# A change to a kernel

A Trainium2 kernel in raw Bass. Each change is traced through the code before it is run; then its result is given, and at the end why.

## The inputs

From the reference program:

~~~python
kernel_name = 'mk_sandwich_d2_jaxref_r8_7d4318'
~~~

The reference program's inputs, by name, type and shape:

~~~text
L0_attn_hidden_states: float32 [4, 256, 512]
L0_attn_W_in: float32 [2048, 512]
L0_attn_conv_w: float32 [1024, 4]
L0_attn_conv_b: float32 [1024]
L0_attn_W_x: float32 [64, 1024]
L0_attn_W_dt: float32 [1024, 32]
L0_attn_b_dt: float32 [1024]
L0_attn_A_log: float32 [1024, 16]
L0_attn_D: float32 [1024]
L0_attn_W_out: float32 [512, 1024]
L0_ffn_gate_w: int32 [1376, 512]
L0_ffn_gate_s: float32 [1376]
L0_ffn_up_w: int32 [1376, 512]
L0_ffn_up_s: float32 [1376]
L0_ffn_down_w: int32 [512, 1376]
L0_ffn_down_s: float32 [512]
L1_attn_Wq: float32 [4096, 512]
L1_attn_Wkr: float32 [512, 512]
L1_attn_Wdk: float32 [512, 512]
L1_attn_Wupk: float32 [512, 512]
L1_attn_Wupv: float32 [1024, 512]
L1_attn_Wo: float32 [512, 4096]
L1_ffn_w1: float32 [1792, 512]
L1_ffn_mean_w1: float32 [1792, 512]
L1_ffn_w2: float32 [512, 1792]
L1_ffn_mean_w2: float32 [512, 1792]
L1_ffn_w3: float32 [1792, 512]
L1_ffn_mean_w3: float32 [1792, 512]
~~~

## The kernel

This version passes the check below. Parts that the changes do not touch are left out, as marked.

~~~python
import numpy as np
import concourse.bass as bass
from concourse import mybir
F32 = mybir.dt.float32
F32R = mybir.dt.float32r
I32 = mybir.dt.int32
ALU = mybir.AluOpType
ACT = mybir.ActivationFunctionType
AX_X = mybir.AxisListType.X
P = 128
BATCH, SEQ, DM = 4, 256, 512
TOK = BATCH * SEQ
TT = TOK // P
KM = DM // P
HALF = 512
D_IN, N_ST, K_CONV, RANK = 1024, 16, 4, 32
KI = D_IN // P
NX = RANK + 2 * N_ST
F0 = 11
F1 = 14
FF0, FF1 = 1376, 1792
HEADS, GROUPS, HD = 32, 8, 128
HPG = HEADS // GROUPS
QT = SEQ // P
ROPE_HALF = 32
RMS_EPS, LN_EPS = 1e-6, 1e-5
N_DIFF = FF1 * DM
DIFF_COLS = N_DIFF // P
NEG = -1.0e30
C_ID, C_COS, C_SIN = 0, P, P + SEQ
C_COSK, C_SINK, C_MASK, C_END = P + 2 * SEQ, P + 3 * SEQ, P + 4 * SEQ, 2 * P + 4 * SEQ
V_CW = 0
V_CB = V_CW + KI * K_CONV
V_BDT = V_CB + KI
V_AL = V_BDT + KI
V_D = V_AL + BATCH * KI * N_ST
V_END = V_D + BATCH * KI
N_SUMS = 8
KB = 1024
class Places:
    def __init__(self, nc, tag, start, end):
        self.nc, self.tag, self.at, self.end = nc, tag, start, end
    def __call__(self, name, shape, dt=F32):
        size = int(np.prod(shape[1:])) * 4
        t = self.nc.alloc_sbuf_tensor_at(f"{self.tag}_{name}", list(shape), dt, offset=self.at)
        self.at += (size + 31) // 32 * 32
        assert self.at <= self.end, (self.tag, name, self.at - self.end)
        return t
class Stretches:
    def __init__(self, nc, *stretches):
        self.places = [Places(nc, f"stretch{i}", a, b) for i, (a, b) in enumerate(stretches)]
    def __call__(self, name, shape, dt=F32):
        size = int(np.prod(shape[1:])) * 4
        for p in self.places:
            if p.at + size <= p.end:
                return p(name, shape, dt)
        raise ValueError(f"no room for {name}")
class Signals:
    def __init__(self, nc):
        self.nc, self.held = nc, []
    def __call__(self, name):
        self.held.append(self.nc.alloc_semaphore(name))
        return self.held[-1]
    def close(self):
        self.nc.clear_and_free_semaphores(self.held)
        self.nc.all_engine_barrier()
def at_least(eng, sem, value):
    if isinstance(value, int) and value <= 0:
        return
    eng.wait_ge(sem, value)
def paired_steps(eng, n, step, head=3, tail=0):
    pairs = (n - max(2, tail) - head) // 2
    for i in range(head):
        step(i, i % 2)
    if pairs > 0:
        with eng.Fori(0, pairs) as j:
            step(j * 2 + head, 1)
            step(j * 2 + head + 1, 0)
    for i in range(head + 2 * max(pairs, 0), n):
        step(i, i % 2)
def exists(i, n):
    return not isinstance(i, int) or 0 <= i < n
def f32(ap):
    return ap.bitcast(F32)
def by_batch(ap):
    return ap.rearrange("p (b t) -> p b t", b=BATCH)
def cols(i, width):
    return bass.ds(i * width, width)
# ... lines 89 to 93 left out
        @block.sync
        def _(sp):
            xv = x_in.rearrange("(t p) c -> p t c", p=P)
            sp.dma_start(M.x[:, 0:1, :], xv[:, 0:1, :]).then_inc(loaded, 16)
            sp.wait_ge(loaded, 32)
        @block.scalar
        def _(act):
            act.dma_start(M.const[:, 0:P], consts[:, 0:P]).then_inc(loaded, 16)
        @block.gpsimd
        def _(pool):
            nc.gpsimd.memset(M.half[:, :], -0.5).then_inc(made, 1)
            nc.gpsimd.memset(M.ones[:, :], 1.0).then_inc(made, 1)
            pool.wait_ge(made, 2)
    signals.close()
def finish_phase(nc, tag, M, place, K, hidden=None, gate=None, w_raw=None, acc=None,
                 out_scale=None, last_out=None, norm_only=False, ahead=(), x_loads=()):
    signals = Signals(nc)
    sem = lambda n: signals(f"{tag}_{n}")
    proj = hidden is not None
    split_w, split_wl = sem("w_hi"), sem("w_lo")
    gated, h_hi, h_lo = sem("hidden_gated"), sem("hidden_hi"), sem("hidden_lo")
    y_ready, scaled = sem("y_ready"), sem("y_scaled")
    y_stats, y_moments, y_var, y_rstd, y_normed = (sem("y_stats"), sem("y_moments"), sem("y_var"),
                                                   sem("y_rstd"), sem("y_normed"))
    x_new, x_stats, x_moments, x_var, x_rstd, xn_ready = (sem("x_new"), sem("x_stats"), sem("x_moments"),
                                                          sem("x_var"), sem("x_rstd"), sem("xn_ready"))
    ahead_in, x_in = sem("ahead_in"), [sem(f"x_in{i}") for i in range(len(x_loads))]
    transposed, x_hi, x_lo, stored = sem("transposed"), sem("x_hi"), sem("x_lo"), sem("stored")
    if proj:
        wh = place("wh", [P, K, DM], F32R)
        wl = place("wl", [P, K, DM], F32R)
        hh = [place(f"hh{i}", [P, K, P], F32R) for i in range(2)]
        hl = [place(f"hl{i}", [P, K, P], F32R) for i in range(2)]
        hg = [place(f"hg{i}", [P, K, P]) for i in range(2)] if gate is not None else None
    small = place("small", [P, 2, 32])
    tmp = place("tmp", [P, DM])
    xn = [place(f"xn{i}", [P, DM]) for i in range(2)]
    ident = M.const[:, C_ID:C_ID + P]
    ps_y = [M.ps[:, i, :] for i in range(2)]
    ps_t = [M.ps[:, 2 + i, :] for i in range(2)]
    store = last_out is not None
    lag = 1 if norm_only else 2
    def y_of(t, s):
        if not proj:
            return acc[:, bass.ds(t, 1), :].rearrange("p a c -> p (a c)")
        return tmp[:, :] if out_scale is not None else ps_y[s]
    def x_of(t):
        return M.x[:, t, :]
    with nc.Block() as block:
        @block.sync
        def _(sp):
            for i, (_, dst, src) in enumerate(x_loads):
                sp.dma_start(dst, src).then_inc(x_in[i], 16)
            for dst, src in ahead:
                sp.dma_start(dst, src).then_inc(ahead_in, 16)
            for t in range(TT if store else 0):
                sp.wait_ge(x_new, t + 1)
                sp.dma_start(last_out[t * P:(t + 1) * P, :], M.x[:, t, :]).then_inc(stored, 16)
            if store:
                sp.wait_ge(stored, 16 * TT)
            if ahead:
                sp.wait_ge(ahead_in, 16 * len(ahead))
        @block.tensor
        def _(pe):
            def transposes(t, s):
                at_least(pe, xn_ready, t + 1)
                at_least(pe, x_lo, t - 1)
                for c in range(KM):
                    mm = nc.tensor.transpose(ps_t[s][:, c * P:(c + 1) * P], xn[s][:, c * P:(c + 1) * P], ident)
                mm.then_inc(transposed, 1)
            def step(t, s):
                if proj and t < TT:
                    at_least(pe, h_hi, t + 1)
                    at_least(pe, h_lo, t + 1)
                    at_least(pe, scaled if out_scale is not None else y_normed, t - 1)
                    for k in range(K):
                        if isinstance(t, int) and t == 0:
                            pe.wait_ge(split_w, k + 1)
                            pe.wait_ge(split_wl, k + 1)
                        nc.tensor.matmul(ps_y[s], hh[s][:, k, :], wh[:, k, :], start=(k == 0), stop=False)
                        nc.tensor.matmul(ps_y[s], hh[s][:, k, :], wl[:, k, :], start=False, stop=False)
                        mm = nc.tensor.matmul(ps_y[s], hl[s][:, k, :], wh[:, k, :], start=False, stop=(k == K - 1))
                    mm.then_inc(y_ready, 1)
                if not store and t >= lag:
                    transposes(t - lag, (t - lag) % 2)
            for t in range(TT + (0 if store else lag)):
                step(t, t % 2)
        @block.scalar
        def _(act):
            def hidden_hi(t, s):
                at_least(act, y_ready, t - 1)
                src = hidden(t, s)
                if gate is not None:
                    at_least(act, gated, t + 1)
                    src = hg[s][:, :, :]
                nc.scalar.activation(hh[s][:, :, :], src, ACT.Copy).then_inc(h_hi, 1)
            def x_high(t, s):
                at_least(act, transposed, t + 1)
                nc.scalar.activation(M.xh[:, :, cols(t, P)], ps_t[s].rearrange("p (c q) -> p c q", c=KM), ACT.Copy).then_inc(x_hi, 1)
            def step(t, s):
                if proj and t + 1 < TT:
                    hidden_hi(t + 1, 1 - s)
                if not store and t > lag:
                    x_high(t - lag - 1, (t - lag - 1) % 2)
            if proj:
                hidden_hi(0, 0)
                for k in range(K):
                    nc.scalar.activation(wh[:, k, :], w_raw[:, k, :], ACT.Copy).then_inc(split_w, 1)
            for t in range(TT + (0 if store else lag + 1)):
                step(t, t % 2)
        @block.gpsimd
        def _(pool):
            def gating(t, s):
                if gate is not None and t < TT:
                    at_least(pool, h_lo, t - 1)
                    nc.gpsimd.tensor_tensor(hg[s][:, :, :], hidden(t, s), gate(t, s),
                                            ALU.mult).then_inc(gated, 1)
            def hidden_low(t, s):
                src = hidden(t, s) if gate is None else hg[s][:, :, :]
                at_least(pool, y_ready, t - 1)
                at_least(pool, h_hi, t + 1)
                nc.gpsimd.tensor_tensor(hl[s][:, :, :], src, f32(hh[s][:, :, :]), ALU.subtract).then_inc(h_lo, 1)
            def rstd(var, done, out, t, s, col):
                at_least(pool, var, t + 1)
                nc.gpsimd.tensor_tensor(small[:, s, out:out + 1], small[:, s, col:col + 1], M.half[:, :],
                                        ALU.pow).then_inc(done, 1)
            to_new = 0 if proj or norm_only else 1
            def step(t, s):
                if not norm_only and t < TT:
                    rstd(y_var, y_rstd, 9, t, s, 8)
                if proj and t + 2 < TT:
                    hidden_low(t + 2, s)
                if not store and 0 <= t - to_new < TT:
                    rstd(x_var, x_rstd, 25, t - to_new, (t - to_new) % 2, 24)
                if proj:
                    gating(t + 3, 1 - s)
            if proj:
                gating(0, 0)
                gating(1, 1)
                hidden_low(0, 0)
                hidden_low(1, 1)
                gating(2, 0)
            for t in range(TT + to_new):
                step(t, t % 2)
        @block.vector
        def _(dve):
            def x_norm(t, s):
                at_least(dve, x_rstd, t + 1)
                at_least(dve, transposed, t - 1)
                nc.vector.tensor_scalar(xn[s][:, :], x_of(t), small[:, s, 22:23], small[:, s, 25:26],
                                        ALU.subtract, ALU.mult).then_inc(xn_ready, 1)
            def x_low(t, s):
                dve.wait_ge(x_hi, t + 1)
                nc.vector.tensor_tensor(M.xl[:, :, cols(t, P)], ps_t[s].rearrange("p (c q) -> p c q", c=KM),
                                        f32(M.xh[:, :, cols(t, P)]), ALU.subtract).then_inc(x_lo, 1)
            def y_moments_of(t, s):
                if proj:
                    at_least(dve, y_ready, t + 1)
                y = y_of(t, s)
                if out_scale is not None:
                    at_least(dve, x_new, t)
                    nc.vector.tensor_tensor(y, ps_y[s], out_scale[:, :], ALU.mult).then_inc(scaled, 1)
                    at_least(dve, scaled, t + 1)
                nc.vector.bn_stats(small[:, s, 0:6], y).then_inc(y_stats, 1)
                at_least(dve, y_stats, t + 1)
                nc.vector.bn_aggr(small[:, s, 6:8], small[:, s, 0:6]).then_inc(y_moments, 1)
                at_least(dve, y_moments, t + 1)
                nc.vector.tensor_scalar(small[:, s, 8:9], small[:, s, 7:8], LN_EPS, None, ALU.add).then_inc(y_var, 1)
            def residual(t, s):
                at_least(dve, y_rstd, t + 1)
                at_least(dve, x_new, t)
                nc.vector.tensor_scalar(tmp[:, :], y_of(t, s), small[:, s, 6:7], small[:, s, 9:10],
                                        ALU.subtract, ALU.mult).then_inc(y_normed, 1)
                at_least(dve, y_normed, t + 1)
                nc.vector.tensor_tensor(x_of(t), x_of(t), tmp[:, :], ALU.add).then_inc(x_new, 1)
            def x_moments_of(t, s):
                if not norm_only:
                    at_least(dve, x_new, t + 1)
                for i, (first, _, _) in enumerate(x_loads):
                    if first == t:
                        dve.wait_ge(x_in[i], 16)
                nc.vector.bn_stats(small[:, s, 16:22], x_of(t)).then_inc(x_stats, 1)
                at_least(dve, x_stats, t + 1)
                at_least(dve, xn_ready, t - 1)
                nc.vector.bn_aggr(small[:, s, 22:24], small[:, s, 16:22]).then_inc(x_moments, 1)
                at_least(dve, x_moments, t + 1)
                nc.vector.tensor_scalar(small[:, s, 24:25], small[:, s, 23:24], LN_EPS, None, ALU.add).then_inc(x_var, 1)
            to_new = 0 if proj or norm_only else 1
            to_norm, to_low = to_new + 1, lag + 1
            def step(t):
                if not norm_only and t < TT:
                    y_moments_of(t, t % 2)
                if not (store or norm_only) and 0 <= t - to_norm < TT:
                    x_norm(t - to_norm, (t - to_norm) % 2)
                if 0 <= t - to_new < TT:
                    if not norm_only:
                        residual(t - to_new, (t - to_new) % 2)
                    if not store:
                        x_moments_of(t - to_new, (t - to_new) % 2)
                if norm_only and 0 <= t - to_norm < TT:
                    x_norm(t - to_norm, (t - to_norm) % 2)
                if not store and 0 <= t - to_low < TT:
                    x_low(t - to_low, (t - to_low) % 2)
            if proj:
                for k in range(K):
                    dve.wait_ge(split_w, k + 1)
                    nc.vector.tensor_tensor(wl[:, k, :], w_raw[:, k, :], f32(wh[:, k, :]), ALU.subtract).then_inc(split_wl, 1)
            for t in range(TT + max(to_norm, to_low)):
                step(t)
    signals.close()
def widen_phase(nc, tag, M, place, F, kind, raw_dram, base_dram=None, hidden=None,
                x_conv=None, gate=None, scales=None, coeff=None, second=None, diff=None, raw=None, base=None, ahead=()):
    signals = Signals(nc)
    sem = lambda n: signals(f"{tag}_{n}")
    raw_in, ahead_in = [sem("raw_in0"), sem("raw_in1")], sem("ahead_in")
    w_diff, w_sign, w_full, w_hi, w_lo = (sem("w_diff"), sem("w_sign"), sem("w_full"),
                                                  sem("w_hi"), sem("w_lo"))
    prod, first_done, second_done = sem("products"), sem("first_done"), sem("second_done")
    tap = sem("tap")
    d_in, d_sub, d_abs = [sem("diff_in0"), sem("diff_in1")], sem("diff_sub"), sem("diff_abs")
    WC = 2 * KM * P
    RC = WC + DM if kind == "diff" else WC
    wh = [place(f"wh{i}", [P, 2, KM, P], F32R) for i in range(2)]
    wl = [place(f"wl{i}", [P, 2, KM, P], F32R) for i in range(2)]
    mid = [place(f"mid{i}", [P, TOK]) for i in range(2 if kind != "diff" else 1)]
    if kind == "diff":
        full = [place(f"full{i}", [P, RC]) for i in range(2)]
    if diff is not None:
        DC = DIFF_COLS // N_SUMS
        dw = [place(f"dw{i}", [P, 3, DC]) for i in range(2)]
        dm = [place(f"dm{i}", [P, 3, DC]) for i in range(2)]
        tail = F - N_SUMS + 1
    else:
        tail = 0
    flat = lambda t: t[:, :, :, :].rearrange("p a k o -> p (a k o)")
    ps = [[M.ps[:, 4 * s + 2 * a:4 * s + 2 * a + 2, :].rearrange("p a c -> p (a c)") for a in range(2)] for s in range(2)]
    with nc.Block() as block:
        @block.sync
        def _(sp):
            def step(f, s):
                at_least(sp, w_full if kind == "diff" else w_lo, f - 1)
                if not (isinstance(f, int) and f < 2):
                    sp.dma_start(raw[s][:, :], raw_dram[:, cols(f, RC)]).then_inc(raw_in[s], 16)
                    if kind == "diff":
                        sp.dma_start(base[s][:, :], base_dram[:, cols(f, RC)]).then_inc(raw_in[s], 16)
                if diff is not None and exists(f, N_SUMS):
                    at_least(sp, d_abs, f * 3 - 3)
                    for a, (w, m) in enumerate(diff["pairs"]):
                        sp.dma_start(dw[s][:, a, :], w[:, cols(f, DC)]).then_inc(d_in[s], 16)
                        sp.dma_start(dm[s][:, a, :], m[:, cols(f, DC)]).then_inc(d_in[s], 16)
            paired_steps(sp, F, step, tail=tail)
            for dst, src in ahead:
                sp.dma_start(dst, src).then_inc(ahead_in, 16)
# ... lines 347 to 351 left out
        def _(pe):
            def step(f, s):
                at_least(pe, w_hi, f + 1)
                at_least(pe, w_lo, f + 1)
                at_least(pe, first_done, f - 1)
                at_least(pe, second_done, f - 1)
                for a in range(2):
                    for k in range(KM):
                        for w, x in ((wh, M.xh), (wh, M.xl), (wl, M.xh)):
                            for h in range(2):
                                mm = nc.tensor.matmul(ps[s][a][:, h * HALF:(h + 1) * HALF], w[s][:, a, k, :],
                                                      x[:, k, h * HALF:(h + 1) * HALF],
                                                      start=(k == 0 and w is wh and x is M.xh),
                                                      stop=(k == KM - 1 and w is wl))
                    mm.then_inc(prod, 1)
            paired_steps(pe, F, step)
        @block.scalar
        def _(act):
            def prepare(f, s):
                if kind == "diff":
                    at_least(act, w_diff, f + 1)
                    nc.scalar.activation(full[s][:, :], full[s][:, :], ACT.Sign).then_inc(w_sign, 1)
                    at_least(act, w_full, f + 1)
                    src = full[s][:, 0:WC]
                else:
                    at_least(act, raw_in[s], (f - s) * 8)
                    src = raw[s][:, 0:WC]
                at_least(act, prod, 2 * (f - 1))
                nc.scalar.activation(flat(wh[s]), src, ACT.Copy).then_inc(w_hi, 1)
            def differences(f, s):
                for a in range(3):
                    at_least(act, d_sub, 3 * f + a + 1)
                    nc.scalar.activation(dw[s][:, a, :], dw[s][:, a, :], ACT.Abs,
                                         accum_out=diff["sums"][:, a, bass.ds(f, 1)]).then_inc(d_abs, 1)
            def step(f, s):
                if exists(f + 1, F):
                    prepare(f + 1, 1 - s)
                if diff is not None and exists(f, N_SUMS):
                    differences(f, s)
                if kind == "ssm":
                    at_least(act, prod, 2 * f + 1)
                    at_least(act, first_done, f - 1)
                    nc.scalar.activation(mid[s][:, :], ps[s][0], ACT.Identity, bias=M.vec[:, bass.ds(f + V_CB, 1)],
                                         scale=M.vec[:, bass.ds(f * K_CONV + V_CW + K_CONV - 1, 1)]).then_inc(tap, 1)
                    at_least(act, prod, 2 * f + 2)
                    nc.scalar.activation(gate[:, :, cols(f, SEQ)], by_batch(ps[s][1]),
                                         ACT.Silu).then_inc(second_done, 1)
                    at_least(act, tap, 4 * f + 4)
                    nc.scalar.activation(x_conv[:, :, cols(f, SEQ)], by_batch(mid[s][:, :]),
                                         ACT.Silu).then_inc(first_done, 1)
                else:
                    m = mid[s % len(mid)]
                    at_least(act, prod, 2 * f + 1)
                    at_least(act, second_done, f - len(mid) + 1)
                    sc = scales[0][:, bass.ds(f, 1)] if kind == "int" else 1.0
                    nc.scalar.activation(m[:, :], ps[s][0], ACT.Silu, scale=sc).then_inc(first_done, 1)
            prepare(0, 0)
            paired_steps(act, F, step, tail=tail)
        @block.gpsimd
        def _(pool):
            def lows(f, s):
                if kind == "diff":
                    at_least(pool, w_full, f + 1)
                at_least(pool, w_hi, f + 1)
                src = full[s][:, 0:WC] if kind == "diff" else raw[s][:, 0:WC]
                nc.gpsimd.tensor_tensor(flat(wl[s]), src, f32(flat(wh[s])), ALU.subtract).then_inc(w_lo, 1)
            def difference(f, s):
                at_least(pool, raw_in[s], (f - s) * 16)
                at_least(pool, w_lo, f - 1)
                nc.gpsimd.tensor_tensor(full[s][:, :], raw[s][:, :], base[s][:, :], ALU.subtract).then_inc(w_diff, 1)
            def step(f, s):
                if kind != "int":
                    lows(f, s)
                if kind == "diff" and exists(f + 2, F):
                    difference(f + 2, s)
                if diff is not None and exists(f, N_SUMS):
                    at_least(pool, d_in[s], (f - s) * 48 + 96)
                    for a in range(3):
                        nc.gpsimd.tensor_tensor(dw[s][:, a, :], dw[s][:, a, :], dm[s][:, a, :], ALU.subtract).then_inc(d_sub, 1)
# ... lines 431 to 436 left out
        def _(dve):
            def int_lows(f, s):
                at_least(dve, w_hi, f + 1)
                nc.vector.tensor_tensor(flat(wl[s]), raw[s][:, :], f32(flat(wh[s])), ALU.subtract).then_inc(w_lo, 1)
            def whole(f, s):
                at_least(dve, w_sign, f + 1)
                for a, lo, hi in ((0, 0, WC // 2), (1, WC // 2, WC), (2, WC, RC)):
                    src = full[s][:, lo:hi]
                    dst = second[0][:, bass.ds(f, 1), :].rearrange("p a c -> p (a c)") if a == 2 else src
                    ins = nc.vector.scalar_tensor_tensor(dst, src, coeff[:, a:a + 1], base[s][:, lo:hi], ALU.mult, ALU.add)
                ins.then_inc(w_full, 1)
            def step(f, s):
                if kind == "int" and exists(f + 1, F):
                    int_lows(f + 1, 1 - s)
                if kind == "diff" and exists(f + 1, F):
                    whole(f + 1, 1 - s)
                if kind == "ssm":
                    m = mid[s][:, :].rearrange("p (b t) -> p b t", b=BATCH)
                    src = ps[s][0].rearrange("p (b t) -> p b t", b=BATCH)
                    for j in range(1, K_CONV):
                        at_least(dve, tap, 4 * f + j)
                        nc.vector.scalar_tensor_tensor(m[:, :, j:SEQ], src[:, :, 0:SEQ - j],
                                                       M.vec[:, bass.ds(f * K_CONV + V_CW + K_CONV - 1 - j, 1)],
                                                       m[:, :, j:SEQ], ALU.mult, ALU.add).then_inc(tap, 1)
                else:
                    at_least(dve, prod, 2 * f + 2)
                    at_least(dve, first_done, f + 1)
                    sc = scales[1][:, bass.ds(f, 1)] if kind == "int" else 1.0
                    nc.vector.scalar_tensor_tensor(hidden[:, bass.ds(f, 1), :].rearrange("p a c -> p (a c)"), ps[s][1],
                                                   sc, mid[s % len(mid)][:, :], ALU.mult, ALU.mult).then_inc(second_done, 1)
            if kind == "diff":
                whole(0, 0)
# ... lines 469 to 474 left out
def ssm_parameters(nc, M, place, x_conv, dt, bc_dram, wx, wdt, block_mean, bm, cm):
    signals = Signals(nc)
    sem = lambda n: signals(f"par_{n}")
# ... lines 478 to 490 left out
    with nc.Block() as block:
        @block.sync
        def _(sp):
            sp.wait_ge(normed, 2)
            for b in range(BATCH):
                sp.dma_start(bc_dram[b, :, :], ssm[RANK:NX, b * SEQ:(b + 1) * SEQ]).then_inc(stored, 16)
            sp.wait_ge(stored, 16 * BATCH)
            sp.dma_start(bm[:, :, :], bc_dram[0:1, 0:N_ST, :].broadcast_to((P, N_ST, SEQ))).then_inc(loaded, 16)
            sp.dma_start(cm[:, :, :], bc_dram[0:1, N_ST:2 * N_ST, :].broadcast_to((P, N_ST, SEQ))).then_inc(loaded, 16)
            sp.wait_ge(loaded, 32)
        @block.tensor
        def _(pe):
            def mean(h):
                pe.wait_ge(squared, h + 1)
                nc.tensor.matmul(ps_m[:, h * HALF:(h + 1) * HALF], block_mean[:, :],
                                 sq[:, h * HALF:(h + 1) * HALF], start=True, stop=True).then_inc(mean_ready, 1)
# ... lines 507 to 525 left out
        def _(act):
# ... lines 527 to 534 left out
            for f in range(KI):
                act.wait_ge(pre, f + 1)
                nc.scalar.activation(log1p[:, f * TOK:(f + 1) * TOK], ps_dt[f % 2], ACT.Abs,
                                     bias=M.vec[:, V_BDT + f:V_BDT + f + 1]).then_inc(magnitude, 1)
                act.wait_ge(magnitude, f + 1)
                nc.scalar.activation(log1p[:, f * TOK:(f + 1) * TOK], log1p[:, f * TOK:(f + 1) * TOK],
                                     ACT.Exp, scale=-1.0).then_inc(exped, 1)
            for f in range(KI):
                act.wait_ge(exped, f + 1)
                nc.scalar.activation(log1p[:, f * TOK:(f + 1) * TOK], log1p[:, f * TOK:(f + 1) * TOK],
                                     ACT.Ln, bias=1.0).then_inc(logged, 1)
        @block.vector
        def _(dve):
            nc.vector.memset(ssm[NX:P, :], 0.0).then_inc(pad_zero, 1)
            dve.wait_ge(a_exp, 1)
            nc.vector.tensor_scalar(M.vec[:, V_AL:V_D], M.vec[:, V_AL:V_D], -1.0, None, ALU.mult).then_inc(a_done, 1)
            for h in range(2):
                half = slice(h * HALF, (h + 1) * HALF)
                dve.wait_ge(mean_ready, h + 1)
                nc.vector.tensor_scalar(sq[:, half], ps_m[:, half], RMS_EPS, None, ALU.add).then_inc(eps_added, 1)
                dve.wait_ge(rooted, h + 1)
                nc.vector.reciprocal(sq[:, half], sq[:, half]).then_inc(inverse, 1)
                dve.wait_ge(inverse, h + 1)
                dve.wait_ge(kept, h + 1)
                nc.vector.tensor_tensor(ssm[0:NX, half], raw[:, half], sq[:, half], ALU.mult).then_inc(normed, 1)
            for f in range(KI):
                dve.wait_ge(magnitude, f + 1)
                bias = M.vec[:, V_BDT + f:V_BDT + f + 1]
                nc.vector.tensor_scalar(dt[:, :, f * SEQ:(f + 1) * SEQ], by_batch(ps_dt[f % 2]), bias, 0.0,
                                        ALU.add, ALU.max).then_inc(positive, 1)
            for f in range(KI):
                dve.wait_ge(logged, f + 1)
                dve.wait_ge(positive, f + 1)
                part = dt[:, :, f * SEQ:(f + 1) * SEQ]
                nc.vector.tensor_tensor(part, part, by_batch(log1p[:, f * TOK:(f + 1) * TOK]), ALU.add).then_inc(dt_done, 1)
    signals.close()
def scan_phase(nc, M, place, x_conv, dt, bc_dram, bm, cm, w_next, w_next_dram):
    signals = Signals(nc)
    sem = lambda n: signals(f"scan_{n}")
    NH, PIECES = N_ST // 2, 8
    NP = N_ST // PIECES
    W = NH * SEQ
    SLOTS = 4
# ... lines 578 to 587 left out
    ps_y = [M.ps[:, i, 0:SEQ] for i in range(2)]
    flat_x = x_conv[:, :, :].rearrange("p b c -> p (b c)")
    flat_dt = dt[:, :, :].rearrange("p b c -> p (b c)")
    def pairs(eng, body):
        body(0, 0)
        with eng.Fori(1, KI // 2) as j:
            body(0, j)
        with eng.Fori(1, BATCH) as b:
            with eng.Fori(0, KI // 2) as j:
                body(b, j)
    with nc.Block() as block:
        @block.sync
        def _(sp):
            def load(b):
                for h in range(2):
                    at_least(sp, inflow_in, b * 2 * KI - 1 + h)
                    sp.dma_start(bm[:, h * NH:(h + 1) * NH, :],
                                 bc_dram[bass.ds(b, 1), h * NH:(h + 1) * NH, :].broadcast_to((P, NH, SEQ))).then_inc(b_in[h], 16)
                for h in range(2):
                    at_least(sp, weighted, b * PIECES * KI - 4 + 4 * h)
                    sp.dma_start(cm[:, h * NH:(h + 1) * NH, :],
                                 bc_dram[bass.ds(b, 1), N_ST + h * NH:N_ST + (h + 1) * NH, :].broadcast_to((P, NH, SEQ))).then_inc(c_in[h], 16)
# ... lines 610 to 614 left out
        def _(pool):
            pool.sem_inc(slots_free, SLOTS)
            def body(b, j):
                for r in range(2):
                    s = b * KI + j * 2 + r
                    at_least(pool, inflow_in, s * 2 - 2)
                    nc.gpsimd.tensor_tensor(u[r][:, :], flat_dt[:, cols(s, SEQ)], flat_x[:, cols(s, SEQ)],
                                            ALU.mult).then_inc(u_ready, 1)
                    pool.wait_ge(u_ready, s + 1)
                    for h in range(2):
                        at_least(pool, b_in[h], b * 16)
                        pool.wait_ge(slots_free, s * 2 + h + 1)
                        nc.gpsimd.tensor_tensor(slot[2 * r + h].rearrange("p (n t) -> p n t", n=NH),
                                                bm[:, h * NH:(h + 1) * NH, :],
                                                u[r][:, :].rearrange("p (a t) -> p a t", a=1).broadcast_to((P, NH, SEQ)),
                                                ALU.mult).then_inc(inflow_in, 1)
            pairs(pool, body)
        @block.scalar
        def _(act):
            act.wait_ge(heads_zero, 2)
            def finish(s, r):
                nc.scalar.activation(flat_x[:, cols(s, SEQ)], ps_y[r], ACT.Copy).then_inc(finished, 1)
            def body(b, j):
                for r in range(2):
                    s = b * KI + j * 2 + r
                    nc.scalar.activation(xd[r][:, :], flat_x[:, cols(s, SEQ)], ACT.Identity,
                                         scale=M.vec[:, bass.ds(s + V_D, 1)]).then_inc(skip_ready, 1)
                    for c in range(PIECES):
                        last = c == 4 and not (isinstance(s, int) and s == 0)
# ... lines 644 to 656 left out
        def _(dve):
            def part(r, c):
                return slot[2 * r + c // 4][:, (c % 4) * NP * SEQ:(c % 4 + 1) * NP * SEQ]
            def weigh(b, s, r, c):
                dve.wait_ge(scanned, s * PIECES + c + 1)
                if c % 4 == 0:
                    at_least(dve, c_in[c // 4], b * 16)
                nc.vector.tensor_tensor(part(r, c), state[c % 4], cm[:, c * NP:(c + 1) * NP, :].rearrange("p n t -> p (n t)"),
                                        ALU.mult).then_inc(weighted, 1)
            def body(b, j):
                for r in range(2):
                    s = b * KI + j * 2 + r
                    for c in range(PIECES):
# ... lines 670 to 672 left out
                        at_least(dve, weighted, s * PIECES + c - 3)
                        nc.vector.tensor_tensor_scan(state[c % 4], decay[c % 2], part(r, c), 0.0, ALU.mult, ALU.add).then_inc(scanned, 1)
                        if c > 0:
                            weigh(b, s, r, c - 1)
# ... lines 677 to 702 left out
def key_value_phase(nc, M, place, spare, raw, K, V, ch, cl, w_kv, w_v, wq_raw, wqh, wql, wq):
    signals = Signals(nc)
    sem = lambda n: signals(f"kv_{n}")
    R = ROPE_HALF
    NF, VC = 3 * KM, GROUPS * HD
    BUFS = 4
# ... lines 709 to 712 left out
    RING = 3
# ... lines 714 to 728 left out
    def weight(it):
        kind, i = items[it]
        if kind == "step":
            return raw[it % RING][:, 0:KM * P], wh[i % RING][:, :], wl[i % RING][:, :]
        return raw[it % RING][:, :], vwh[:, i, :], vwl[:, i, :]
    with nc.Block() as block:
        @block.sync
        def _(sp):
            for it, (kind, i) in enumerate(items):
                if it < RING:
                    continue
                sp.wait_ge(w_lo, it - RING + 1)
                src, dst = (w_kv[:, i * KM * P:(i + 1) * KM * P], raw[it % RING][:, 0:KM * P]) if kind == "step" else (w_v[:, i, :], raw[it % RING][:, :])
                sp.dma_start(dst, src).then_inc(raw_in[it % RING], 16)
            sp.wait_ge(w_lo, len(items))
            sp.wait_ge(prod, NF)
            sp.dma_start(wq_raw[:, :], wq[:, 0:KM * HPG * HD]).then_inc(q_in, 16)
            sp.wait_ge(q_in, 16)
# ... lines 747 to 793 left out
            def high(it):
                kind, i = items[it]
                at_least(act, raw_in[it % RING], it // RING * 16)
                if kind == "step":
                    at_least(act, prod, i - RING + 1)
                src, hi, _ = weight(it)
                nc.scalar.activation(hi, src, ACT.Copy).then_inc(w_hi, 1)
# ... lines 801 to 829 left out
        def _(pool):
            def low(it):
                pool.wait_ge(w_hi, it + 1)
                src, hi, lo = weight(it)
                nc.gpsimd.tensor_tensor(lo, src, f32(hi), ALU.subtract).then_inc(w_lo, 1)
            done = 0
            for f in range(NF):
# ... lines 837 to 839 left out
                if kinds[f] == "rotated":
                    j = (f - KM) // 2
                    pool.wait_ge(turned_done, 4 * j + 4)
                    nc.gpsimd.tensor_tensor(by_batch(turned[j % 2][:, :]), by_batch(turned[j % 2][:, :]), table(C_SINK),
                                            ALU.mult).then_inc(sine_done, 1)
            pool.wait_ge(q_hi, 1)
            nc.gpsimd.tensor_tensor(wql[:, :, :].rearrange("p k o -> p (k o)"), wq_raw[:, :],
                                    f32(wqh[:, :, :].rearrange("p k o -> p (k o)")), ALU.subtract).then_inc(q_lo, 1)
        @block.vector
        def _(dve):
            def add_turned(j):
                dve.wait_ge(cosine_done, j + 1)
                dve.wait_ge(sine_done, j + 1)
                for q in range(4):
                    rows, to = slice(q * R, (q + 1) * R), (q % 2) * 2 * R
                    nc.vector.tensor_tensor(K[to:to + R, 2 * j + q // 2, :], direct[j % 2][rows, :], turned[j % 2][rows, :],
                                            ALU.add).then_inc(rotated, 1)
            nc.vector.tensor_reduce(M.row_sums[:, :], M.diff_sums[:, :, :], AX_X, ALU.add).then_inc(rows, 1)
            dve.wait_ge(total, 1)
            nc.vector.tensor_scalar(M.coeff[:, :], M.ps[:, 7, 0:3], 1.0 / N_DIFF, None, ALU.mult).then_inc(coeff_done, 1)
            for f in range(NF):
                src = ps[f % BUFS]
# ... lines 862 to 864 left out
                elif kinds[f] == "rotated":
                    j = (f - KM) // 2
                    dve.wait_ge(turned_done, 4 * j + 4)
                    at_least(dve, rotated, 4 * (j - 1))
                    nc.vector.tensor_tensor(by_batch(direct[j % 2][:, :]), by_batch(src), table(C_COSK), ALU.mult).then_inc(cosine_done, 1)
                else:
                    j = (f - KM) // 2
# ... lines 872 to 877 left out
def attention_phase(nc, M, place, raw, wqh, wql, K, V, acc, wq, wo):
    signals = Signals(nc)
    sem = lambda n: signals(f"att_{n}")
    U = GROUPS * BATCH
    SCALE = float(HD) ** -0.5
# ... lines 883 to 890 left out
    QC = HPG * HD
# ... lines 892 to 903 left out
    X = [M.ps[:, 5 + i, :] for i in range(3)]
# ... lines 905 to 907 left out
    def groups(eng, body):
        for b in range(BATCH):
            body(0, b)
        with eng.Fori(1, GROUPS - 1) as g:
            for b in range(BATCH):
                body(g, b)
        for b in range(BATCH):
            body(GROUPS - 1, b)
    def more(g, b):
        return not (isinstance(g, int) and g == GROUPS - 1 and b == BATCH - 1)
    def after(g, b):
        return (g, b + 1) if b < BATCH - 1 else (g + 1, 0)
    with nc.Block() as block:
        @block.sync
        def _(sp):
            def load(g):
                if not isinstance(g, int):
                    sp.wait_ge(wo_lo, g)
                    sp.dma_start(raw[:, :], wq[:, cols(g, KM * QC)]).then_inc(raw_in, 16)
                at_least(sp, wq_lo, g)
                sp.dma_start(raw[:, :], wo[:, cols(g, HPG * DM)]).then_inc(raw_in, 16)
            load(0)
            with sp.Fori(1, GROUPS) as g:
                load(g)
# ... lines 932 to 947 left out
            def scores(g, b):
                v = g * BATCH + b
                pe.wait_ge(q_done, v + 1)
                at_least(pe, exped, v)
                keys = K[:, bass.ds(g, 1), :].rearrange("p a t -> p (a t)")
                for h in range(HPG):
                    nc.tensor.matmul(s0[:, h, :], q[:, h, 0:P], keys[:, b * SEQ:b * SEQ + P], start=True, stop=True)
                for h in range(HPG):
                    mm = nc.tensor.matmul(s1[:, h, :], q[:, h, P:SEQ], keys[:, b * SEQ:(b + 1) * SEQ], start=True, stop=True)
                mm.then_inc(scored, 1)
# ... lines 958 to 988 left out
            def body(g, b):
                if more(g, b):
                    queries(*after(g, b))
                if b > 0:
                    output(g, b - 1)
                elif not (isinstance(g, int) and g == 0):
                    output(g - 1, BATCH - 1)
                attend(g, b)
                if more(g, b):
                    scores(*after(g, b))
# ... lines 999 to 1004 left out
            def turn(g, b):
                v = g * BATCH + b
                act.wait_ge(q_prod, v + 1)
                at_least(act, q_done, v)
                nc.scalar.activation(turned[0:64, :], ps_q[64:128, :], ACT.Copy)
                nc.scalar.activation(turned[64:128, :], ps_q[0:64, :], ACT.Copy).then_inc(q_turned, 1)
            def exps(g, b):
                v = g * BATCH + b
                act.wait_ge(neg_max, v + 1)
                at_least(act, flipped, v * 3)
                at_least(act, inverse, v)
                for h in range(HPG):
                    nc.scalar.activation(pa[:, h, :], s0[:, h, :], ACT.Exp, bias=nm[:, h:h + 1], scale=SCALE,
                                         accum_out=sums[:, h:h + 1])
                for h in range(HPG):
                    ins = nc.scalar.activation(pb[:, h, :], s1[:, h, :], ACT.Exp, bias=nm[:, 4 + h:5 + h], scale=SCALE,
                                               accum_out=sums[:, 4 + h:5 + h])
                ins.then_inc(exped, 1)
            def query_weights(g):
                at_least(act, raw_in, g * 32)
                at_least(act, q_prod, g * BATCH)
                nc.scalar.activation(flat(wqh), raw[:, :], ACT.Copy).then_inc(wq_hi, 1)
            def output_weights(g):
                act.wait_ge(raw_in, g * 32 + 16)
                at_least(act, o_prod, g * BATCH * QT)
                nc.scalar.activation(flat(woh), raw[:, :], ACT.Copy).then_inc(wo_hi, 1)
# ... lines 1031 to 1053 left out
        def _(pool):
            def sine(g, b):
                v = g * BATCH + b
                pool.wait_ge(q_turned, v + 1)
                nc.gpsimd.tensor_tensor(heads(turned[:, :]), heads(turned[:, :]), over_heads(C_SIN, SEQ), ALU.mult).then_inc(q_sine, 1)
            def query_weights(g):
                pool.wait_ge(wq_hi, g)
                nc.gpsimd.tensor_tensor(flat(wql), raw[:, :], f32(flat(wqh)), ALU.subtract).then_inc(wq_lo, 1)
            def output_weights(g):
                pool.wait_ge(wo_hi, g + 1)
                nc.gpsimd.tensor_tensor(flat(wol), raw[:, :], f32(flat(woh)), ALU.subtract).then_inc(wo_lo, 1)
            def body(g, b):
                if more(g, b):
                    sine(*after(g, b))
                if b == 2 and not (isinstance(g, int) and g == GROUPS - 1):
                    query_weights(g + 1)
                if b == 0:
                    output_weights(g)
# ... lines 1072 to 1074 left out
        def _(dve):
            def cosine(g, b):
                v = g * BATCH + b
                dve.wait_ge(q_turned, v + 1)
                nc.vector.tensor_tensor(heads(direct[:, :]), heads(ps_q), over_heads(C_COS, SEQ), ALU.mult).then_inc(q_cosine, 1)
            def rotate(g, b):
                v = g * BATCH + b
                dve.wait_ge(q_cosine, v + 1)
                dve.wait_ge(q_sine, v + 1)
                at_least(dve, scored, v)
                nc.vector.tensor_tensor(flat(q), direct[:, :], turned[:, :], ALU.add).then_inc(q_done, 1)
            def maxima(g, b):
                v = g * BATCH + b
                dve.wait_ge(scored, v + 1)
                nc.vector.tensor_tensor(s0, s0, over_heads(C_MASK, P), ALU.add).then_inc(masked, 1)
                nc.vector.tensor_tensor(s1[:, :, P:SEQ], s1[:, :, P:SEQ], over_heads(C_MASK, P), ALU.add).then_inc(masked, 1)
                dve.wait_ge(masked, v * 2 + 2)
                at_least(dve, exped, v)
                nc.vector.tensor_reduce(mx[:, 0:4], s0, AX_X, ALU.max).then_inc(maxed, 1)
                nc.vector.tensor_reduce(mx[:, 4:8], s1, AX_X, ALU.max).then_inc(maxed, 1)
                dve.wait_ge(maxed, v * 2 + 2)
                nc.vector.tensor_scalar(nm[:, :], mx[:, :], -SCALE, None, ALU.mult).then_inc(neg_max, 1)
            def probabilities(g, b):
                v = g * BATCH + b
                dve.wait_ge(exped, v + 1)
                at_least(dve, normed, v)
                nc.vector.reciprocal(inv[:, :], sums[:, :]).then_inc(inverse, 1)
                dve.wait_ge(inverse, v + 1)
                for h in range(HPG):
                    nc.vector.tensor_scalar(pa[:, h, :], pa[:, h, :], inv[:, h:h + 1], None, ALU.mult)
                for h in range(HPG):
                    ins = nc.vector.tensor_scalar(pb[:, h, :], pb[:, h, :], inv[:, 4 + h:5 + h], None, ALU.mult)
                ins.then_inc(normed, 1)
            def accumulate(v, b):
                for t in range(QT):
                    dve.wait_ge(o_prod, v * QT + t + 1)
                    nc.vector.tensor_tensor(acc[:, QT * b + t, :], X[t], acc[:, QT * b + t, :], ALU.add).then_inc(added, 1)
            def body(g, b):
                v = g * BATCH + b
# ... lines 1114 to 1138 left out
def program(nc, D, out, stop_after=None, taps=None):
    M = type("Memory", (), {})()
    M.ps = nc.alloc_psum_tensor("psum", [P, 8, HALF], F32)
# ... lines 1142 to 1177 left out
    RC = (2 * KM * P + DM)
# ... lines 1179 to 1181 left out
    def step_weights(buffers, dram, width):
        return [(b[:, 0:width], dram[:, i * width:(i + 1) * width]) for i, b in enumerate(buffers)]
# ... lines 1184 to 1217 left out
    K, V = att("k", [P, GROUPS, TOK]), att("v", [P, TT, GROUPS * HD])
# ... lines 1219 to 1253 left out
def stationary(w, tiles=None):
    o, i = w.shape
    return w.reshape(o // P, P, i // P, P).transpose(3, 0, 2, 1)
def rows_padded(w, n):
    return np.concatenate([w, np.zeros((n - w.shape[0],) + w.shape[1:], w.dtype)])
def contraction_major(w):
    o, i = w.shape
    return np.ascontiguousarray(w.T.reshape(i // P, P, o).transpose(1, 0, 2))
def lay_out(a):
# ... lines 1263 to 1265 left out
    L = {"x": a["L0_attn_hidden_states"].reshape(TOK, DM), "const": c, "block_mean": m}
# ... lines 1267 to 1293 left out
def kernel(**inputs):
    import concourse.bacc as bacc
    from concourse.bass_utils import run_bass_kernel_spmd
    nc = bacc.Bacc("TRN2", target_bir_lowering=False, num_devices=1)
    arrays = lay_out({n: np.asarray(v) for n, v in inputs.items()})
    D = {n: nc.dram_tensor(f"in_{n}", v.shape, mybir.dt.from_np(v.dtype), kind="ExternalInput").ap() for n, v in arrays.items()}
    D["bc"] = nc.dram_tensor("bc_rows", (BATCH, 2 * N_ST, SEQ), F32).ap()
    out = nc.dram_tensor("out", (TOK, DM), F32, kind="ExternalOutput").ap()
    program(nc, D, out)
    r = run_bass_kernel_spmd(nc, [{f"in_{n}": v for n, v in arrays.items()}], core_ids=[0])
    return r.results[0]["out"].reshape(BATCH, SEQ, DM)
~~~

## The check

Each version is built for the chip and then run in the instruction-level simulator with its race detector on. The run must end, and the outputs must be finite and agree with the reference within bounds. A version can fail by a data race, a semaphore race, a deadlock, NaN or inf, wrong values, a read of memory that it has not written, or a refusal by the build. The simulator fills memory that was never written with NaN and refuses most reads of bytes that still belong to an earlier tile.

## Change 1, to the kernel above

~~~diff
--- before.py
+++ after.py
@@ -115,6 +115,7 @@
     y_ready, scaled = sem("y_ready"), sem("y_scaled")
     y_stats, y_moments, y_var, y_rstd, y_normed = (sem("y_stats"), sem("y_moments"), sem("y_var"),
                                                    sem("y_rstd"), sem("y_normed"))
+    y_shift, x_shift = sem("y_shift"), sem("x_shift")
     x_new, x_stats, x_moments, x_var, x_rstd, xn_ready = (sem("x_new"), sem("x_stats"), sem("x_moments"),
                                                           sem("x_var"), sem("x_rstd"), sem("xn_ready"))
     ahead_in, x_in = sem("ahead_in"), [sem(f"x_in{i}") for i in range(len(x_loads))]
@@ -136,7 +137,7 @@
     def y_of(t, s):
         if not proj:
             return acc[:, bass.ds(t, 1), :].rearrange("p a c -> p (a c)")
-        return tmp[:, :] if out_scale is not None else ps_y[s]
+        return ps_y[s]
     def x_of(t):
         return M.x[:, t, :]
     with nc.Block() as block:
@@ -165,7 +166,7 @@
                 if proj and t < TT:
                     at_least(pe, h_hi, t + 1)
                     at_least(pe, h_lo, t + 1)
-                    at_least(pe, scaled if out_scale is not None else y_normed, t - 1)
+                    at_least(pe, x_new, t - 1)
                     for k in range(K):
                         if isinstance(t, int) and t == 0:
                             pe.wait_ge(split_w, k + 1)
@@ -190,9 +191,22 @@
             def x_high(t, s):
                 at_least(act, transposed, t + 1)
                 nc.scalar.activation(M.xh[:, :, cols(t, P)], ps_t[s].rearrange("p (c q) -> p c q", c=KM), ACT.Copy).then_inc(x_hi, 1)
+            def y_norm(t, s):
+                act.wait_ge(y_shift, t + 1)
+                nc.scalar.activation(ps_y[s], ps_y[s], ACT.Identity, scale=small[:, s, 9:10],
+                                     bias=small[:, s, 10:11]).then_inc(y_normed, 1)
+            def x_norm(t, s):
+                act.wait_ge(x_shift, t + 1)
+                at_least(act, transposed, t - 1)
+                nc.scalar.activation(xn[s][:, :], x_of(t), ACT.Identity, scale=small[:, s, 25:26],
+                                     bias=small[:, s, 26:27]).then_inc(xn_ready, 1)
             def step(t, s):
                 if proj and t + 1 < TT:
                     hidden_hi(t + 1, 1 - s)
+                if proj and not store and 0 <= t - 1 < TT:
+                    x_norm(t - 1, 1 - s)
+                if proj and t < TT:
+                    y_norm(t, s)
                 if not store and t > lag:
                     x_high(t - lag - 1, (t - lag - 1) % 2)
             if proj:
@@ -251,7 +265,6 @@
                     at_least(dve, y_ready, t + 1)
                 y = y_of(t, s)
                 if out_scale is not None:
-                    at_least(dve, x_new, t)
                     nc.vector.tensor_tensor(y, ps_y[s], out_scale[:, :], ALU.mult).then_inc(scaled, 1)
                     at_least(dve, scaled, t + 1)
                 nc.vector.bn_stats(small[:, s, 0:6], y).then_inc(y_stats, 1)
@@ -259,6 +272,19 @@
                 nc.vector.bn_aggr(small[:, s, 6:8], small[:, s, 0:6]).then_inc(y_moments, 1)
                 at_least(dve, y_moments, t + 1)
                 nc.vector.tensor_scalar(small[:, s, 8:9], small[:, s, 7:8], LN_EPS, None, ALU.add).then_inc(y_var, 1)
+            def y_shift_of(t, s):
+                at_least(dve, y_rstd, t + 1)
+                at_least(dve, y_normed, t - 1)
+                nc.vector.tensor_scalar(small[:, s, 10:11], small[:, s, 6:7], -1.0, small[:, s, 9:10],
+                                        ALU.mult, ALU.mult).then_inc(y_shift, 1)
+            def x_shift_of(t, s):
+                at_least(dve, x_rstd, t + 1)
+                at_least(dve, xn_ready, t - 1)
+                nc.vector.tensor_scalar(small[:, s, 26:27], small[:, s, 22:23], -1.0, small[:, s, 25:26],
+                                        ALU.mult, ALU.mult).then_inc(x_shift, 1)
+            def add_y(t, s):
+                at_least(dve, y_normed, t + 1)
+                nc.vector.tensor_tensor(x_of(t), ps_y[s], x_of(t), ALU.add).then_inc(x_new, 1)
             def residual(t, s):
                 at_least(dve, y_rstd, t + 1)
                 at_least(dve, x_new, t)
@@ -280,6 +306,18 @@
                 nc.vector.tensor_scalar(small[:, s, 24:25], small[:, s, 23:24], LN_EPS, None, ALU.add).then_inc(x_var, 1)
             to_new = 0 if proj or norm_only else 1
             to_norm, to_low = to_new + 1, lag + 1
+            def step_proj(t):
+                if t < TT:
+                    y_moments_of(t, t % 2)
+                if not store and 0 <= t - to_low < TT:
+                    x_low(t - to_low, (t - to_low) % 2)
+                if not store and 0 <= t - 1 < TT:
+                    x_shift_of(t - 1, (t - 1) % 2)
+                if t < TT:
+                    y_shift_of(t, t % 2)
+                    add_y(t, t % 2)
+                    if not store:
+                        x_moments_of(t, t % 2)
             def step(t):
                 if not norm_only and t < TT:
                     y_moments_of(t, t % 2)
@@ -299,7 +337,10 @@
                     dve.wait_ge(split_w, k + 1)
                     nc.vector.tensor_tensor(wl[:, k, :], w_raw[:, k, :], f32(wh[:, k, :]), ALU.subtract).then_inc(split_wl, 1)
             for t in range(TT + max(to_norm, to_low)):
-                step(t)
+                if proj:
+                    step_proj(t)
+                else:
+                    step(t)
     signals.close()
 def widen_phase(nc, tag, M, place, F, kind, raw_dram, base_dram=None, hidden=None,
                 x_conv=None, gate=None, scales=None, coeff=None, second=None, diff=None, raw=None, base=None, ahead=()):
~~~

### Trace

**Step 1. The hunks in order.**
- Two semaphores, `y_shift` and `x_shift`, are added in `finish_phase`.
- `y_of` with `proj` now always gives `ps_y[s]` (PSUM bank 0 or 1), where `tmp` used to hold the scaled case.
- PE's gate before it reuses `ps_y[s]` moves from `scaled`/`y_normed` to `x_new`, value t - 1.
- ACT gains `y_norm` (in place on `ps_y[s]`, reading `small` columns 9 and 10) and `x_norm` (writes `xn[s]`, reading columns 25 and 26). Both are placed in ACT's `step` ahead of `x_high`.
- `y_moments_of` loses `at_least(dve, x_new, t)`.
- DVE gains `y_shift_of` (column 10), `x_shift_of` (column 26) and `add_y`.
- DVE gains `step_proj`, used in place of `step` when `proj`.

**Step 2. Semaphores and columns.** `small` is `[P, 2, 32]`, so columns 10 and 26 fit, and neither overlaps 0:10 or 16:26. Both semaphores come through `sem(...)`, so `signals.close()` clears them. No SBUF is added.

**Step 3. Is bank reuse by PE ordered?** PE at t=2 writes bank 0 after `x_new` reaches 1. That increment comes from `add_y(0)`, which waited for `y_normed >= 1`. The matmul's overwrite therefore follows the scaling, the statistics, the ACT rewrite and the DVE read of tile 0. At t=7 the wait is for 6, which is tile 5 in the same bank 1. Closed by `at_least(pe, x_new, t - 1)`.

**Step 4. Do ACT and DVE meet in one bank?** `y_norm(t)` waits for `y_shift` at t+1. DVE issues that after `bn_aggr` has waited for `y_stats`, so the bank's statistics read is complete. DVE next touches the bank in `add_y(t)`, after `y_normed >= t + 1`. PE meanwhile works in the other bank. No collision follows.

**Step 5. Operand rules.** ACT reads and writes fp32 in PSUM, which the Trainium skill's PSUM page allows. `add_y` has one PSUM tensor input and one SBUF input, within the one-PSUM-input rule. The shift instructions take one immediate and one `[P, 1]` fp32 scalar, also legal on VectorE.

**Step 6. Are the small columns ordered?** Pool writes column 9 for t=2 after `y_var >= 3`. DVE reaches that after `add_y(1)` waited for `y_normed >= 2`, so `y_norm(0)` has finished reading. Column 10 at t=2 waits for `y_normed >= 1`. Column 25 at t=2 follows `x_moments_of(2)`, which waits for `xn_ready >= 1`; column 26 waits for the same value. The first reads are also fed: `x_norm(0)` waits for `x_shift >= 1`, which follows `x_rstd >= 1`, which follows `x_var`, which follows `x_new >= 1`.

**Step 7. Does the removed `x_new` wait expose anything?** It guarded `tmp` against the previous `residual`. The projected path no longer writes `tmp`, so the guard has no remaining object there.

**Step 8. Trips 0 to 2 with `proj` and not `store`.** Here `lag = 2`, `to_new = 0` and `to_low = lag + 1 = 3`.
- t=0. DVE does `y_moments_of(0)`, `y_shift_of(0)`, then waits in `add_y(0)`. ACT does `hidden_hi(1)`, then `y_norm(0)`, which frees `add_y(0)` and `x_moments_of(0)`.
- t=1. DVE does the moments of 1, `x_shift_of(0)` and `y_shift_of(1)`. ACT does `hidden_hi(2)` after `y_ready >= 1`, then `x_norm(0)` after `x_shift >= 1`, then `y_norm(1)`.
- t=2. DVE does the moments of 2, `x_shift_of(1)`, `y_shift_of(2)`, `add_y(2)`. ACT does `hidden_hi(3)`, `x_norm(1)`, `y_norm(2)`. The test `t > lag` is 2 > 2, false, so there is no `x_high`. PE does matmul 2 and `transposes(0)`, with `xn_ready >= 1` met.

After this trip `x_hi` is 0, `y_shift` is 3, `x_shift` is 2.

**Step 9. Trip t=3: does `x_low` find its `x_hi`?** PE's matmul 3 needs `x_new >= 2`, which is met, so `y_ready` reaches 4 and `y_moments_of(3)` passes. The next DVE line is `x_low(t - to_low, ...)`, that is `x_low(0)`, with `dve.wait_ge(x_hi, t + 1)`: `x_hi >= 1`. Only `x_high` increments `x_hi`.

In ACT's step 3 the queue holds `hidden_hi(4)`, `x_norm(2)`, `y_norm(3)`, then `x_high(0)`. `x_norm(2)` has `act.wait_ge(x_shift, t + 1)`, value 3. The third `x_shift` increment is `x_shift_of(2)`, which `step_proj(3)` places after `x_low(0)`. Even past that, `y_norm(3)` wants `y_shift >= 4`, from `y_shift_of(3)`, also after `x_low(0)`.

So DVE stands at `x_hi >= 1` with the increment behind ACT's `x_norm(2)`, while ACT stands at `x_shift >= 3` with the increment behind DVE's `x_low(0)`. The Trainium skill's PSUM page gives ScalarE and VectorE queues as strict FIFO, so neither can pass its blocked instruction.

**Step 10. Can another engine break the cycle?** Pool increments neither `x_hi` nor `x_shift`; PE increments `y_ready` and `transposed` only; SP touches neither. `hidden_hi(4)` waits for `y_ready >= 3`, already met, so ACT does arrive at the block. The cycle does not depend on timing.

**Step 11. Is this variant used?** The calls lie in `program`, which is left out. `finish_phase` has a gated projection, an `out_scale` projection, and `widen_phase` has three kinds whose results need projecting. Only the call with `last_out` is a store. A projected call that also produces `M.xh`/`M.xl` for a later phase is what the `not store` branches under `proj` serve. With `store`, `x_low`, `x_norm` and `x_high` drop out and the cycle is absent, so the finding needs one non-final projected phase, which the printed structure strongly indicates.

**Step 12. Weighing.** The data orders in steps 3 to 7 hold, so no race is expected before the block. The fault in step 9 is certain on every schedule at the fourth tile of the first projected, non-storing finish phase. The forecast is that the run stops there with ACT and DVE waiting on each other.

Verdict before the run: it deadlocks (chance of passing: 3 in 100).

### Result

The version deadlocked.

~~~text
DeadlockException: Deadlock detected!
simulate(): machine quiescent with 10 timeline(s) still parked — deadlock:
  Core 0: ACT waits for DVE, DVE waits for ACT.
  The program has branches, so an instruction said to be still to come may never run.
  Core 0: ACT is stuck at I-3224 (EventSemaphore, just before kernel.py:201): fa_x_shift (Sem113) is 2 and must be >= 3. DVE I-3428 (TensorScalarPtr, kernel.py:283) would add 1, but comes 2 instructions after I-3425, where DVE is stuck; 5 more instructions would add to it.
  Core 0: DVE is stuck at I-3425 (TensorTensor, kernel.py:261): fa_x_hi (Sem122) is 0 and must be >= 1. ACT I-3229 (Activation, kernel.py:193) would add 1, but comes 3 instructions after I-3224, where ACT is stuck; 7 more instructions would add to it.
  Core 0: SP is stuck at I-3554 (EventSemaphore, just after kernel.py:149): barrier_Pool_Activation_PE_DVE_SP_release (Sem97) is 0 and must be >= 1. PL I-3557 (EventSemaphore, just before kernel.py:65) would add 4, but comes 19 instructions after I-3317, where PL is stuck; 15 more instructions would add to it.
  Core 0: PL is stuck at I-3317 (TensorTensor, kernel.py:229): fa_hidden_hi (Sem103)
~~~

## Trying a fix

Step 9 found this fault. ACT I-3224 is `x_norm(2)`, with `fa_x_shift` 2 of 3; DVE I-3425 is `x_low(0)`, with `fa_x_hi` 0 of 1. The repair must issue `x_high(0)` before ACT's new waits; its own input, `transposed >= 1`, needs neither blocked instruction.

~~~diff
--- before.py
+++ after.py
@@ -204,10 +204,10 @@
                 if proj and t + 1 < TT:
                     hidden_hi(t + 1, 1 - s)
+                if not store and t > lag:
+                    x_high(t - lag - 1, (t - lag - 1) % 2)
                 if proj and not store and 0 <= t - 1 < TT:
                     x_norm(t - 1, 1 - s)
                 if proj and t < TT:
                     y_norm(t, s)
-                if not store and t > lag:
-                    x_high(t - lag - 1, (t - lag - 1) % 2)
             if proj:
                 hidden_hi(0, 0)
~~~

At trip t, `x_high(t - 3)` needs only PE's transposes from trip t - 1, whose `xn_ready` came from ACT trip t - 2. DVE then passes `x_low` and feeds `x_norm` and `y_norm`. Pool's `h_hi` wait is released by ACT's next trip. Counts and space stay the same, and the tail trips pair up. What remains is a fault in code that the stopped run never reached, or the rounding of the scale-and-bias form; both look small. Chance of passing: 88 in 100.

The patched version passed the check.

The run confirms that the new order of ACT's queue cures the deadlock, and change 1 stays whole; the patched version was not run on a chip. "The repair must issue `x_high(0)` before ACT's new waits" is too strong: by the code, `x_low` moved behind `x_moments_of` in `step_proj` would also break the cycle, untested. The patch gives up starting `x_norm` and `y_norm` ahead of `x_high`.

## Why change 1 failed

The deciding rule is that an in-order queue cannot pass a blocked wait. The code gives the order, and the Trainium skill's PSUM page states strict FIFO for ScalarE and VectorE. Before the change, ACT's `step` held only `hidden_hi` and `x_high`, and neither waited for work that DVE queued behind that trip's `x_low`. A chip would therefore hang too (not run).

The trace in hindsight. The forecast before the run was right, by the true cause. Steps 8 to 10 decided it, and they hold: the trip on which the lagged stages first meet, the two queues on it, and the absence of any other engine that could release them.

Step 11 rested on the left-out body of `program`. The result settles that doubt, since the stuck semaphores carry the tag `fa` and such a projected, non-storing phase is run.

The order claims in steps 3 to 7 are not contradicted: the patched version keeps those lines and passes the race detector, which settles nothing about the chip.

To carry over. When per-tile work is moved between two in-order engines that signal each other both ways, write out both queues for the first trip on which every lagged stage is active, and check that no two waits close a cycle, in which the increment that each engine awaits lies behind the wait at which the other stands. Check the first and last trips as well, where some stages are absent.
